# A change to a kernel

A Trainium2 kernel in Tile. Each change is traced through the code before it is run; then its result is given, and at the end why.

## The reference

~~~python
import numpy as np
import jax
import jax.numpy as jnp
def _softmax(x, axis=-1):
    return jax.nn.softmax(x, axis=axis)
def _gelu(x):
    return jax.nn.gelu(x, approximate=True)
def _silu(x):
    return jax.nn.silu(x)
def _sigmoid(x):
    return jax.nn.sigmoid(x)
def _layernorm(x, axis=-1, eps=1e-05):
    m = jnp.mean(x, axis=axis, keepdims=True)
    v = jnp.var(x, axis=axis, keepdims=True)
    return (x - m) / jnp.sqrt(v + eps)
def _scatter_add(tgt, idx, src, axis=0):
    return tgt.at[idx].add(src)
def _segment_sum(src, seg, n):
    return jax.ops.segment_sum(src, seg, n)
kernel_name = 'mk_gnn_resnorm_d1_gnn_r8_0426aa'
def setup_inputs(seed: int=0):
    np.random.seed(seed)
    _w = jnp.asarray
    def _rec_inputs():
        import jax
        import jax.numpy as jnp
        _gk = jax.random.key(seed)
        x = -0.0009044 + 1 * jax.random.normal(jax.random.fold_in(_gk, 1), (12500, 64), jnp.float32)
        src = jax.random.randint(jax.random.fold_in(_gk, 2), (200000,), 0, 12500, jnp.int32)
        dst = jnp.minimum((12500 * jax.random.uniform(jax.random.fold_in(_gk, 3), (200000,)) ** 2.0).astype(jnp.int32), 99999)
        _o = jnp.argsort(dst, stable=True)
        src = src[_o]
        dst = dst[_o]
        edge_attr_64 = 0.000189758 + 1.00013 * jax.random.normal(jax.random.fold_in(_gk, 11), (200000, 64), jnp.float32)
        edge_weight1 = jax.random.uniform(jax.random.fold_in(_gk, 13), (200000, 1), jnp.float32, 0.0, 4.99999)
        return (x, src, dst, edge_attr_64, edge_weight1)
    x, src, dst, edge_attr_64, edge_weight1 = _rec_inputs()
    def _L0_gnn_setup():
        import jax, jax.numpy as jnp
        import numpy as np
        N_NODES = 3125
        N_EDGES = 100000
        NODE = 64
        EDGE = 64
        CUTOFF = 5.0
        def ssp(x):
            return jax.nn.softplus(x) - jnp.log(2.0)
        key = jax.random.key(seed)
        ks = jax.random.split(key, 12)
        s = 0.1
        return {'node_state': jax.random.normal(ks[0], (N_NODES, NODE), dtype=jnp.float32), 'edges': jax.random.randint(ks[1], (N_EDGES, 2), 0, N_NODES, dtype=jnp.int64 if jax.config.jax_enable_x64 else jnp.int32), 'edge_state': jax.random.normal(ks[2], (N_EDGES, EDGE), dtype=jnp.float32), 'edges_distance': jax.random.uniform(ks[3], (N_EDGES, 1), dtype=jnp.float32) * CUTOFF, 'We1': jax.random.normal(ks[4], (EDGE, NODE), dtype=jnp.float32) * s, 'be1': jnp.zeros((NODE,), dtype=jnp.float32), 'We2': jax.random.normal(ks[5], (NODE, NODE), dtype=jnp.float32) * s, 'be2': jnp.zeros((NODE,), dtype=jnp.float32), 'Wn1': jax.random.normal(ks[6], (2 * NODE, 2 * NODE), dtype=jnp.float32) * s, 'bn1': jnp.zeros((2 * NODE,), dtype=jnp.float32), 'Wn2': jax.random.normal(ks[7], (2 * NODE, NODE), dtype=jnp.float32) * s, 'bn2': jnp.zeros((NODE,), dtype=jnp.float32), 'Ws1': jax.random.normal(ks[8], (NODE, NODE), dtype=jnp.float32) * s, 'bs1': jnp.zeros((NODE,), dtype=jnp.float32), 'Ws2': jax.random.normal(ks[9], (NODE, NODE), dtype=jnp.float32) * s, 'bs2': jnp.zeros((NODE,), dtype=jnp.float32)}
    _L0_gnn_all = _L0_gnn_setup()
    _L0_gnn_in = {k: v for k, v in _L0_gnn_all.items() if k in ('We1', 'be1', 'We2', 'be2', 'Wn1', 'bn1', 'Wn2', 'bn2', 'Ws1', 'bs1', 'Ws2', 'bs2')}
    del _L0_gnn_all
    return {'x': x, 'src': src, 'dst': dst, 'edge_attr_64': edge_attr_64, 'edge_weight1': edge_weight1, 'L0_gnn_We1': _L0_gnn_in['We1'], 'L0_gnn_be1': _L0_gnn_in['be1'], 'L0_gnn_We2': _L0_gnn_in['We2'], 'L0_gnn_be2': _L0_gnn_in['be2'], 'L0_gnn_Wn1': _L0_gnn_in['Wn1'], 'L0_gnn_bn1': _L0_gnn_in['bn1'], 'L0_gnn_Wn2': _L0_gnn_in['Wn2'], 'L0_gnn_bn2': _L0_gnn_in['bn2'], 'L0_gnn_Ws1': _L0_gnn_in['Ws1'], 'L0_gnn_bs1': _L0_gnn_in['bs1'], 'L0_gnn_Ws2': _L0_gnn_in['Ws2'], 'L0_gnn_bs2': _L0_gnn_in['bs2']}
def reference(x, src, dst, edge_attr_64, edge_weight1, L0_gnn_We1, L0_gnn_be1, L0_gnn_We2, L0_gnn_be2, L0_gnn_Wn1, L0_gnn_bn1, L0_gnn_Wn2, L0_gnn_bn2, L0_gnn_Ws1, L0_gnn_bs1, L0_gnn_Ws2, L0_gnn_bs2):
    import jax
    import jax.numpy as jnp
    def _L0_gnn_ref(node_state, edges, edge_state, edges_distance, We1, be1, We2, be2, Wn1, bn1, Wn2, bn2, Ws1, bs1, Ws2, bs2):
        import jax, jax.numpy as jnp
        import numpy as np
        N_NODES = 3125
        N_EDGES = 100000
        NODE = 64
        EDGE = 64
        CUTOFF = 5.0
        def ssp(x):
            return jax.nn.softplus(x) - jnp.log(2.0)
        num_edges = edges.shape[0]
        nodes = node_state[edges].reshape(num_edges, -1)
        gates = ssp(edge_state @ We1 + be1) @ We2 + be2
        soft_cutoff = 1.0 - jax.nn.sigmoid(5.0 * (edges_distance - (CUTOFF - 1.5)))
        gates = gates * soft_cutoff
        h = ssp(nodes @ Wn1 + bn1) @ Wn2 + bn2
        messages = h * gates
        message_sum = jnp.zeros_like(node_state).at[edges[:, 1]].add(messages)
        new_state = node_state + (ssp(message_sum @ Ws1 + bs1) @ Ws2 + bs2)
        return new_state
    edge_index_t = jnp.stack([src, dst], axis=1)
    x = _layernorm(x + _L0_gnn_ref(x, edge_index_t, edge_attr_64, edge_weight1, L0_gnn_We1, L0_gnn_be1, L0_gnn_We2, L0_gnn_be2, L0_gnn_Wn1, L0_gnn_bn1, L0_gnn_Wn2, L0_gnn_bn2, L0_gnn_Ws1, L0_gnn_bs1, L0_gnn_Ws2, L0_gnn_bs2), axis=-1)
    return x
_drawn_inputs = setup_inputs
def setup_inputs(seed=0):
    import zlib
    import numpy as np
    out = dict(_drawn_inputs(seed))
    spreads = {'L0_gnn_be1': (0.0, 0.1),
     'L0_gnn_be2': (0.0, 0.1),
     'L0_gnn_bn1': (0.0, 0.402),
     'L0_gnn_bn2': (0.0, 0.1),
     'L0_gnn_bs1': (0.0, 0.367),
     'L0_gnn_bs2': (0.0, 0.1)}
    factors = {}
    for name, (base, spread) in spreads.items():
        noise = np.random.default_rng([zlib.crc32(name.encode()), seed]).standard_normal(out[name].shape)
        drawn = base * np.exp(spread * noise) if base else spread * noise
        out[name] = jnp.asarray(drawn.astype(out[name].dtype))
    for name, factor in factors.items():
        out[name] = (out[name] * factor).astype(out[name].dtype)
    return out
~~~

## The kernel

This version passes the check below.

~~~python
from contextlib import ExitStack
from itertools import zip_longest
from math import ceil, sqrt
import concourse.bass as bass
import concourse.tile as tile
from concourse import mybir
from concourse._compat import with_exitstack
F32 = mybir.dt.float32
BF16 = mybir.dt.bfloat16
I32 = mybir.dt.int32
AF = mybir.ActivationFunctionType
OP = mybir.AluOpType
AX = mybir.AxisListType
PSUM = bass.MemoryType.PSUM
DRAM = bass.MemoryType.DRAM
DVE = mybir.EngineType.DVE
SP = mybir.EngineType.SP
P = 128
D = 64
HE = 256
GE = 2 * HE
W = 42
DW = D + W
PIECES = 3
NB = 512
K = 4
AHEAD = 20
LOADS = 5
MARGIN = 3
CUTOFF = 5.0
EPS = 1e-5
LN2 = 0.6931471805599453
BIG = 30.0
def block_steps(N, NG):
    return [ceil(NG * sqrt(min(1.0, (b + 1) * NB / N))) + MARGIN for b in range(-(-N // NB))]
@with_exitstack
def gnn_resnorm_kernel(ctx: ExitStack, tc: tile.TileContext, a: dict, out: bass.AP):
    nc = tc.nc
    x = a["x"]
    N = x.shape[0]
    NG = a["eT"].shape[1]
    NR = a["dst_h"].shape[1]
    NH = 2 * NG
    NCH = a["xT"].shape[1]
    NBL = -(-N // NB)
    WIDE = max(NBL * NB, N - 1 + W)
    assert NCH * P >= N - 1 + W and NR * P >= NH
    REST = LOADS + 2
    const = ctx.enter_context(tc.tile_pool(name="const", bufs=1))
    dram = ctx.enter_context(tc.tile_pool(name="dram", bufs=1, space=DRAM))
    loads = ctx.enter_context(tc.tile_pool(name="loads", bufs=LOADS + 2))
    work = ctx.enter_context(tc.tile_pool(name="work", bufs=2))
    psum = ctx.enter_context(tc.tile_pool(name="psum", bufs=2, space=PSUM))
    def z_tile():
        return psum.tile([P, 2, NB], F32, name="z")
    def gh_tile():
        return psum.tile([P, NB], F32, name="gh")
    low_d = dram.tile([NR, P], F32, name="low_d")
    row_d = dram.tile([PIECES, 4 * D], BF16, name="row_d")
    table = dram.tile([P * NCH, 2 * D], F32, name="table")
    src_i = const.tile([P, NG, K], I32, name="src_i")
    rel = const.tile([P, NG, K], F32, name="rel")
    cut = const.tile([P, NG, K], F32, name="cut")
    base_i = const.tile([1, NR * P], I32, name="base_i")
    far_i = const.tile([1, 1], I32, name="far_i")
    sums = const.tile([P, WIDE], F32, name="sums")
    sizes = {"ident": P, "least": NR, "wnb": 2 * D, "iota": K * W, "we1": 2 * D, "we2": 2 * D, "wn2": D,
             "ws1": 4 * D, "ws2": 2 * D, "bs1": 1}
    consts = const.tile([P, sum(sizes.values())], F32, name="consts")
    packed, at = {}, 0
    for name, n in sizes.items():
        packed[name] = consts[:, at : at + n]
        at += n
    FIRST = P + NR + 2 * D
    ident, least, wn2 = packed["ident"], packed["least"], packed["wn2"]
    wnb = packed["wnb"][: D + 1, :]
    iota = packed["iota"].rearrange("p (k w) -> p k w", k=K)
    we1, we2, ws2 = (packed[name].rearrange("p (h d) -> p h d", h=2) for name in ("we1", "we2", "ws2"))
    ws1 = packed["ws1"].rearrange("p (q o d) -> p q o d", q=2, o=2)
    one = const.tile([P, 1], F32, name="one")
    half = const.tile([P, 1], F32, name="half")
    ones3 = const.tile([PIECES, HE], BF16, name="ones3")
    be3 = const.tile([PIECES, 2, D], BF16, name="be3")
    row3 = const.tile([PIECES, 2, K, D], BF16, name="row3")
    rs3 = const.tile([PIECES, K, D], BF16, name="rs3")
    wns = const.tile([DW, REST, 2, 2 * D], F32, name="wns")
    xgs, eTs = {}, {}
    def gather(g):
        xg = loads.tile([P, K, P], F32, name="xg", bufs=AHEAD + 4)
        for k in range(K):
            nc.gpsimd.indirect_dma_start(
                out=xg[:, k, :D], out_offset=None, in_=x,
                in_offset=bass.IndirectOffsetOnAxis(ap=src_i[:, g, k : k + 1], axis=0))
        xgs[g] = xg
    def load(g):
        eTs[g] = loads.tile([P, HE], F32, name="eT")
        nc.sync.dma_start(eTs[g], a["eT"][:, g, :])
        for h in range(2):
            base = nc.values_load(base_i[0:1, 2 * g + h : 2 * g + h + 1], engines=[SP], min_val=0, max_val=N - 1,
                                  skip_runtime_bounds_check_because="it was clamped to these bounds")
            nc.sync.dma_start(wns[D:DW, g % REST, h, :], table[bass.ds(base, W), :])
    xTs, zs, us, ss, ghs, hs, msgs, scs = ({} for _ in range(8))
    def onehot(g):
        nc.vector.tensor_tensor(xgs[g][:, :, D:DW], iota, rel[:, g, :].to_broadcast([P, K, W]), OP.is_equal)
    def transposes(g):
        tx = psum.tile([DW, K, P], F32, name="tx", bufs=1)
        for k in range(K):
            nc.tensor.transpose(tx[:, k, :], xgs[g][:, k, :DW], ident)
        xTs[g] = tx
    def xcopy(g):
        xT = work.tile([DW, K, P], F32, name="xT")
        nc.scalar.copy(xT, xTs[g])
        xTs[g] = xT.rearrange("f (t h) e -> f h t e", h=2)
    def layer1_edge(g):
        zs[g] = z_tile()
        nc.tensor.matmul(zs[g][:, 0, :HE], be3.rearrange("q h d -> q (h d)"), ones3, start=True, stop=False,
                         skip_group_check=True)
        nc.tensor.matmul(zs[g][:, 0, :HE], we1.rearrange("a h d -> a (h d)"), eTs[g], start=False, stop=True,
                         skip_group_check=True)
    def layer1_node(g, h):
        zn = zs[g][:, h, HE * (1 - h) : HE * (2 - h)]
        nc.tensor.matmul(zn, wns[:, g % REST, h, :], xTs[g][:, h], start=True, stop=True, skip_group_check=True)
    def z_of(g):
        return zs[g].rearrange("p b e -> p (b e)")[:, : 3 * HE]
    def exps(g):
        us[g] = work.tile([P, 3 * HE], F32, name="u")
        nc.scalar.activation(us[g], z_of(g), AF.Exp)
    def logs(g):
        nc.scalar.activation(us[g], us[g], AF.Ln, bias=one)
    def softplus(g):
        ss[g] = work.tile([P, 3, 2, P], F32, name="s", bufs=3)
        nc.vector.scalar_tensor_tensor(ss[g].rearrange("p i t e -> p (i t e)"), us[g], BIG, z_of(g), OP.min, OP.max)
    def layer2_edge(g):
        gh = gh_tile()
        v = gh.rearrange("p (i t h d) -> p i t h d", i=2, t=2, h=2)
        nc.tensor.matmul(gh, ones3[:, :P], row3.rearrange("q i k d -> q (i k d)"), start=True, stop=False,
                         skip_group_check=True)
        for t in range(2):
            nc.tensor.matmul(v[:, 0, t], ss[g][:, 0, t, :], we2, start=False, stop=False, skip_group_check=True)
        ghs[g] = gh.rearrange("p (i k d) -> p i k d", i=2, k=K)
    def layer2_node(g, h):
        for t in range(2):
            nc.tensor.matmul(ghs[g][:, 1, 2 * t + h, :], ss[g][:, 1 + h, t, :], wn2, start=False,
                             stop=h == 1 and t == 1, skip_group_check=True)
    def hcut(g):
        hs[g] = work.tile([P, K, D], F32, name="h")
        nc.vector.tensor_mul(hs[g], ghs[g][:, 1], cut[:, g, :].to_broadcast([P, K, D]))
    def message(g):
        msgs[g] = work.tile([P, K, D], F32, name="msg")
        nc.vector.tensor_mul(msgs[g], ghs[g][:, 0], hs[g])
    def scatter(g):
        sc = psum.tile([P, 2 * W], F32, name="sc", bufs=1)
        for t in range(2):
            nc.tensor.matmul(sc, msgs[g][:, 2 * t : 2 * t + 2, :].rearrange("p h f -> p (h f)"),
                             xgs[g][:, 2 * t : 2 * t + 2, D:DW], start=t == 0, stop=t == 1)
        scs[g] = sc
    def window(g):
        for h in range(2):
            base = nc.values_load(base_i[0:1, 2 * g + h : 2 * g + h + 1], engines=[DVE], min_val=0, max_val=N - 1,
                                  skip_runtime_bounds_check_because="it was clamped to these bounds")
            part = sums[h * D : (h + 1) * D, bass.ds(base, W)]
            nc.vector.tensor_add(part, part, scs[g][h * D : (h + 1) * D, h * W : (h + 1) * W])
    def node_block(b, pool):
        left = N - b * NB
        nq = min(2, -(-left // HE))
        p = min(P, left // 2)
        assert left >= NB or (nq == 1 and left % 2 == 0)
        t = {}
        rows = slice(b * NB, b * NB + nq * p * 2)
        def tile3(name):
            return pool.tile([P, 2, 2, D], F32, name=name, bufs=2)[:p, :nq]
        def small(name):
            return pool.tile([P, 2, 2], F32, name=name, bufs=2)[:p, :nq]
        def hidden(z):
            t["z"] = z[:, 1, HE:]
            for q in range(2):
                nc.tensor.matmul(t["z"], ws1[:, q].rearrange("f o d -> f (o d)"),
                                 sums[:, b * NB + q * HE : b * NB + (q + 1) * HE], start=q == 0, stop=q == 1,
                                 skip_group_check=True)
        def clamp():
            t["y"] = tile3("y")
            nc.sync.dma_start(t["y"], x[rows, :].rearrange("(q p k) d -> p q k d", q=nq, k=2))
            t["l"], t["zb"] = (pool.tile([P, HE], F32, name=name, bufs=2) for name in ("l_s", "zb"))
            nc.vector.tensor_scalar(t["zb"], t["z"], packed["bs1"], None, OP.add)
            nc.vector.tensor_scalar(t["l"], t["zb"], BIG, None, OP.min)
        def logs():
            nc.scalar.activation(t["l"], t["l"], AF.Exp)
            nc.scalar.activation(t["l"], t["l"], AF.Ln, bias=half, scale=0.5)
        def ssp():
            nc.vector.scalar_tensor_tensor(t["l"], t["zb"], -LN2, t["l"], OP.add, OP.max)
        def layer2(z):
            slots = t["l"].rearrange("f (p k) -> f k p", k=2)
            t["u"] = z[:p, 1, HE:].rearrange("p (q k d) -> p q k d", q=2, k=2)
            nc.tensor.matmul(z[:p, 1, HE:], ones3[:, :p], rs3.rearrange("q k d -> q (k d)"), start=True,
                             stop=False, skip_group_check=True)
            for k in range(2):
                nc.tensor.matmul(t["u"][:, :, k, :], slots[:, k, :p], ws2, start=False, stop=k == 1,
                                 skip_group_check=True)
        def center():
            nc.vector.scalar_tensor_tensor(t["y"], t["y"], 2.0, t["u"][:, :nq], OP.mult, OP.add)
            mean = small("mean")
            nc.vector.tensor_reduce(mean, t["y"], AX.X, OP.add)
            nc.vector.tensor_scalar(mean, mean, 1.0 / D, None, OP.mult)
            nc.vector.tensor_sub(t["y"], t["y"], mean.to_broadcast([p, nq, 2, D]))
        def square():
            t["y2"] = tile3("y2")
            nc.scalar.activation(t["y2"], t["y"], AF.Square)
        def variance():
            t["v"] = small("var")
            nc.vector.tensor_reduce(t["v"], t["y2"], AX.X, OP.add)
            nc.vector.tensor_scalar(t["v"], t["v"], 1.0 / D, EPS, OP.mult, OP.add)
        def root():
            t["r"] = small("rstd")
            nc.scalar.activation(t["r"], t["v"], AF.Ln)
            nc.scalar.activation(t["r"], t["r"], AF.Exp, scale=-0.5)
        def store():
            v, r = t["v"], t["r"]
            nc.vector.tensor_mul(v, v, r)
            nc.vector.tensor_mul(v, v, r)
            nc.vector.tensor_scalar(v, v, -0.5, 1.5, OP.mult, OP.add)
            nc.vector.tensor_mul(r, r, v)
            nc.vector.tensor_mul(t["y"], t["y"], r.to_broadcast([p, nq, 2, D]))
            nc.sync.dma_start(out[rows, :].rearrange("(q p k) d -> p q k d", q=nq, k=2), t["y"])
        def then(f, g):
            def both():
                f()
                g()
            return both
        return [(hidden, clamp), (None, then(logs, ssp)), (layer2, center), (None, then(square, variance)),
                (None, then(root, store))]
    def node_part(part):
        if part[0]:
            part[0](z_tile())
        part[1]()
    with tc.manual_schedule():
        cols = a["src_l"].rearrange("p (g k) -> p g k", k=K)
        nc.sync.dma_start(src_i[:, :AHEAD, :], cols[:, :AHEAD, :])
        nc.sync.dma_start(src_i[:, AHEAD:, :], cols[:, AHEAD:, :])
        with tc.tile_pool(name="prep", bufs=1) as prep:
            dst_h = prep.tile([P, NR, HE], I32, name="dst_h")
            nc.sync.dma_start(dst_h, a["dst_h"])
            nc.scalar.dma_start(consts[:, :FIRST], a["consts"][:, :FIRST])
            PARTS = 7
            assert NCH % (2 * PARTS) == 0 and K < NCH // (2 * PARTS) <= 2 * K and NCH * P <= WIDE
            CP = NCH // PARTS
            xT = sums[: D + 1, : NCH * P].rearrange("d (c p) -> d c p", p=P)
            def load_x(i):
                nc.sync.dma_start(xT[:, i * CP : (i + 1) * CP, :], a["xT"][:, i * CP : (i + 1) * CP, :])
            for i in range(3):
                load_x(i)
            dist = cut.rearrange("p g k -> p (g k)")
            nc.sync.dma_start(dist, a["dist_l"])
            dst_i = rel.bitcast(I32)
            nc.sync.dma_start(dst_i.rearrange("p g k -> p (g k)"), a["dst_l"])
            for g in range(min(AHEAD, NG)):
                gather(g)
            nc.vector.memset(one, 1.0)
            nc.vector.memset(half, 0.5)
            nc.vector.memset(ones3, 1.0)
            nln2 = prep.tile([P, 1], F32, name="nln2")
            nc.vector.memset(nln2, -LN2)
            brow = prep.tile([1, 4, D], F32, name="brow")
            nc.scalar.dma_start(brow.rearrange("o i d -> o (i d)"), a["biases"])
            nc.scalar.dma_start(consts[:, FIRST:], a["consts"][:, FIRST:])
            nc.scalar.dma_start(wns[:D].rearrange("f r h o -> f (r h) o"),
                                a["Wn1"][:D, :].rearrange("f (r o) -> f r o", r=1).to_broadcast([D, 2 * REST, 2 * D]))
            dst_f = dst_h.bitcast(F32)
            nc.vector.tensor_copy(dst_f, dst_h)
            low = prep.tile([P, NR], F32, name="low")
            nc.vector.tensor_reduce(low, dst_f, AX.X, OP.min)
            nc.vector.tensor_scalar(low, low, 0.0, float(N - 1), OP.max, OP.min)
            ps = gh_tile()
            nc.tensor.transpose(ps[:NR, :P], low, ident)
            lowT = prep.tile([NR, P], F32, name="lowT")
            nc.vector.tensor_copy(lowT, ps[:NR, :P])
            nc.scalar.dma_start(low_d, lowT)
            base_b = prep.tile([P, NR * P], F32, name="base_b")
            nc.scalar.dma_start(base_b, low_d.rearrange("r p -> (r p)").partition_broadcast(P))
            high = prep.tile([P, NR], F32, name="high")
            nc.vector.tensor_reduce(high, dst_f, AX.X, OP.max)
            nc.vector.tensor_sub(high, high, low)
            nc.vector.tensor_scalar(high, high, float(1 - W), None, OP.add)
            early = prep.tile([P, NR], F32, name="early")
            nc.vector.tensor_sub(early, least, low)
            nc.vector.tensor_max(high, high, early)
            span = prep.tile([P, 1], F32, name="span")
            nc.vector.tensor_reduce(span, high, AX.X, OP.max)
            ps = gh_tile()
            nc.tensor.transpose(ps[:1, :P], span, ident)
            far = prep.tile([1, 1], F32, name="far")
            nc.vector.tensor_reduce(far, ps[:1, :P], AX.X, OP.max)
            nc.vector.tensor_scalar(far_i, far, 0.0, None, OP.is_gt)
            ps = gh_tile()
            for i, w in enumerate((we2[:D, 0, :], wn2)):
                n = w.shape[0]
                nc.tensor.matmul(ps[:1, i * D : (i + 1) * D], nln2[:n], w, start=True, stop=True)
            nc.vector.tensor_add(brow[:, 1:3, :], brow[:, 1:3, :], ps[:1, : 2 * D].rearrange("o (i d) -> o i d", d=D))
            pieces = prep.tile([1, PIECES, 4 * D], BF16, name="pieces")
            rest = brow.rearrange("o i d -> o (i d)")
            for q in range(PIECES):
                nc.vector.tensor_copy(pieces[:, q, :], rest)
                if q < PIECES - 1:
                    nc.vector.tensor_sub(rest, rest, pieces[:, q, :])
            nc.scalar.dma_start(row_d.rearrange("(o q) f -> o q f", o=1), pieces)
            rows = prep.tile([PIECES, 4, D], BF16, name="rows")
            nc.scalar.dma_start(rows.rearrange("q i d -> q (i d)"), row_d)
            for i in range(3, PARTS):
                load_x(i)
            nc.vector.tensor_scalar(dist, dist, CUTOFF - 1.5, 5.0, OP.subtract, OP.mult)
            nc.scalar.activation(dist, dist, AF.Sigmoid)
            nc.scalar.preload_act_table_set("natural_log_exp_and_others")
            nc.vector.tensor_scalar(dist, dist, -1.0, 1.0, OP.mult, OP.add)
            by_node = table.rearrange("(p c) f -> p c f", c=NCH)
            for i in range(PARTS):
                for c in range(i * CP, (i + 1) * CP, CP // 2):
                    m = CP // 2
                    ps = z_tile().rearrange("p b (k f) -> p (b k) f", k=K)
                    for k in range(m):
                        nc.tensor.matmul(ps[:, k, :], xT[:, c + k, :], wnb, start=True, stop=True)
                    tb = prep.tile([P, m, 2 * D], F32, name="tb", bufs=6)
                    nc.scalar.copy(tb[:, :K, :], ps[:, :K, :])
                    nc.vector.tensor_copy(tb[:, K:, :], ps[:, K:m, :])
                    nc.sync.dma_start(by_node[:, c : c + m], tb)
                    nc.vector.memset(sums[:, c * P : WIDE if c + m == NCH else (c + m) * P], 0.0)
                if i == 1:
                    nc.vector.tensor_copy(base_i, base_b[:1])
                    for k in range(2):
                        nc.vector.tensor_copy(be3[:, k, :], rows[:, 0, :])
                    for k in range(K):
                        nc.vector.tensor_copy(row3[:, :, k, :], rows[:, 1:3, :])
                        nc.vector.tensor_copy(rs3[:, k, :], rows[:, 3, :])
                if i == 2:
                    nc.vector.tensor_copy(rel, dst_i)
                    for t in range(2):
                        r = rel[:, :, 2 * t : 2 * t + 2]
                        nc.vector.tensor_sub(r, r, base_b[:, :NH].rearrange("p (g h) -> p g h", h=2))
        with tc.tile_pool(name="finish", bufs=1) as finish:
            steps = block_steps(N, NG)
            todo = []
            for i in range(-4, NG + 2):
                def at(f, g, *more):
                    if 0 <= g < NG:
                        f(g, *more)
                part = todo.pop(0) if todo and i + 1 < NG else None
                if i == -4:
                    for g in range(LOADS - 4):
                        load(g)
                at(load, i + LOADS)
                if i > 0:
                    at(gather, i + AHEAD - 1)
                at(layer2_edge, i - 1)
                at(layer1_edge, i + 1)
                if part and part[0]:
                    part[0](zs[i + 1])
                at(layer1_node, i + 1, 0)
                at(layer1_node, i + 1, 1)
                at(transposes, i + 2)
                at(layer2_node, i - 1, 0)
                at(layer2_node, i - 1, 1)
                at(scatter, i - 2)
                at(xcopy, i + 2)
                at(exps, i + 1)
                at(logs, i + 1)
                at(hcut, i - 1)
                at(message, i - 1)
                at(window, i - 2)
                at(onehot, i + 4)
                at(softplus, i + 1)
                if part:
                    part[1]()
                for b, step in enumerate(steps):
                    if step == i:
                        todo += node_block(b, finish)
            for parts in zip_longest(todo, *[node_block(b, finish) for b, step in enumerate(steps) if step > NG + 1]):
                for part in parts:
                    if part:
                        node_part(part)
    far = nc.values_load(far_i[0:1, 0:1], min_val=0, max_val=1,
                         skip_runtime_bounds_check_because="a comparison's result")
    with tc.If(far > 0), tc.tile_pool(name="outside", bufs=1) as o:
        iota_n = o.tile([P, NB], F32, name="iota_n")
        nc.gpsimd.iota(iota_n, pattern=[[1, NB]], base=0, channel_multiplier=0,
                       allow_small_or_imprecise_dtypes=True)
        wn1 = o.tile([P, 2 * D], F32, name="wn1")
        nc.sync.dma_start(wn1, a["Wn1"])
        bnc = o.tile([P, 1], F32, name="bnc")
        nc.sync.dma_start(bnc, a["bn1"].rearrange("(f o) -> f o", o=1))
        with tc.For_i(0, NG, 1) as g:
            index = [o.tile([P, K], I32, name=f"index{i}") for i in range(2)]
            nc.vector.tensor_copy(index[0], src_i[:, bass.ds(g, 1), :].rearrange("p o k -> p (o k)"))
            nc.sync.dma_start(index[1], a["dst_l"][:, bass.ds(g * K, K)])
            away = o.tile([P, K], F32, name="away")
            nc.vector.tensor_scalar(away, rel[:, bass.ds(g, 1), :].rearrange("p o k -> p (o k)"), float(W), None,
                                    OP.is_ge)
            cutg = o.tile([P, K], F32, name="cutg")
            nc.vector.tensor_copy(cutg, cut[:, bass.ds(g, 1), :].rearrange("p o k -> p (o k)"))
            nc.vector.tensor_mul(away, away, cutg)
            to = o.tile([P, K], F32, name="to")
            nc.vector.tensor_copy(to, index[1])
            e = o.tile([P, HE], F32, name="e")
            nc.sync.dma_start(e, a["eT"][:, bass.ds(g, 1), :].rearrange("p o e -> p (o e)"))
            xg = o.tile([P, K, 2, D], F32, name="xg2")
            for k in range(K):
                for i in range(2):
                    nc.gpsimd.indirect_dma_start(
                        out=xg[:, k, i, :], out_offset=None, in_=x,
                        in_offset=bass.IndirectOffsetOnAxis(ap=index[i][:, k : k + 1], axis=0))
            z = z_tile()
            for k in range(K):
                nc.tensor.transpose(z[:, 0, k * P : (k + 1) * P], xg[:, k].rearrange("p i d -> p (i d)"), ident)
            xT = o.tile([P, NB], F32, name="xT2")
            nc.vector.tensor_copy(xT, z[:, 0, :])
            z = z_tile()
            nc.tensor.matmul(z[:, 1, :HE], be3.rearrange("q h d -> q (h d)"), ones3, start=True, stop=False,
                             skip_group_check=True)
            nc.tensor.matmul(z[:, 1, :HE], we1.rearrange("a h d -> a (h d)"), e, start=False, stop=True,
                             skip_group_check=True)
            nc.tensor.matmul(z[:, 0, :], wn1, xT, start=True, stop=True)
            zf = o.tile([P, 3 * HE], F32, name="zf")
            nc.vector.tensor_scalar(zf[:, :NB], z[:, 0, :], bnc, None, OP.add)
            nc.vector.tensor_copy(zf[:, NB:], z[:, 1, :HE])
            s = o.tile([P, 3 * HE], F32, name="s2")
            nc.scalar.activation(s, zf, AF.Exp)
            nc.scalar.activation(s, s, AF.Ln, bias=one)
            nc.vector.scalar_tensor_tensor(s, s, BIG, zf, OP.min, OP.max)
            gh = gh_tile()
            v = gh.rearrange("p (i k d) -> p i k d", i=2, k=K)
            nc.tensor.matmul(gh, ones3[:, :P], row3.rearrange("q i k d -> q (i k d)"), start=True, stop=False,
                             skip_group_check=True)
            for t in range(2):
                nc.tensor.matmul(v[:, 0, 2 * t : 2 * t + 2, :], s[:, NB + t * P : NB + (t + 1) * P], we2,
                                 start=False, stop=False, skip_group_check=True)
            for k in range(K):
                nc.tensor.matmul(v[:, 1, k, :], s[:, k * P : (k + 1) * P], wn2, start=False, stop=k == K - 1,
                                 skip_group_check=True)
            h = o.tile([P, K, D], F32, name="h2")
            nc.vector.tensor_mul(h, v[:, 1], away.to_broadcast([P, K, D]))
            msg = o.tile([P, K, D], F32, name="msg2")
            nc.vector.tensor_mul(msg, v[:, 0], h)
            for b in range(NBL):
                oh = o.tile([P, K, NB], F32, name="oh2")
                ps = gh_tile()
                for k in range(K):
                    nc.vector.tensor_scalar(oh[:, k, :], iota_n, to[:, k : k + 1], None, OP.is_equal)
                    nc.tensor.matmul(ps[:D], msg[:, k, :], oh[:, k, :], start=k == 0, stop=k == K - 1)
                part = sums[:D, b * NB : (b + 1) * NB]
                nc.vector.tensor_add(part, part, ps[:D])
                nc.vector.tensor_scalar(to, to, float(-NB), None, OP.add)
        for b in range(NBL):
            for part in node_block(b, o):
                node_part(part)
def layouts(inputs):
    import numpy as np
    x = np.asarray(inputs["x"])
    src, dst = (np.asarray(inputs[n]) for n in ("src", "dst"))
    dist = np.asarray(inputs["edge_weight1"])[:, 0]
    edge = np.asarray(inputs["edge_attr_64"])
    N, E = x.shape[0], src.shape[0]
    NG = -(-E // GE)
    NR = -(-2 * NG // P)
    NCH = -(-(N - 1 + W) // P)
    def padded(v, n, fill):
        return np.concatenate([v, np.full((n - v.shape[0],) + v.shape[1:], fill, v.dtype)])
    def lanes(v, fill):
        v = padded(v, NG * GE, fill).reshape(NG, 2, 2, P)
        return np.ascontiguousarray(v.transpose(3, 0, 2, 1).reshape(P, NG * K))
    out = {"x": np.ascontiguousarray(x)}
    out["src_l"] = lanes(src, 0)
    out["dst_l"] = lanes(dst, dst[-1])
    out["dist_l"] = lanes(dist, 1e6)
    out["dst_h"] = np.ascontiguousarray(padded(dst, NR * P * HE, dst[-1]).reshape(NR, P, HE).transpose(1, 0, 2))
    e = padded(edge, NG * GE, 0.0).reshape(NG, 2, HE, D)
    out["eT"] = np.ascontiguousarray(e.transpose(1, 3, 0, 2).reshape(2 * D, NG, HE))
    t = padded(x, NCH * P, 0.0).reshape(P, NCH, D).transpose(2, 1, 0)
    out["xT"] = np.ascontiguousarray(np.concatenate([t, np.ones_like(t[:1])]))
    steps = block_steps(N, NG)
    least = np.zeros(NR * P, np.float32)
    for b, step in enumerate(steps):
        least[2 * (step - 1) : 2 * NG] = (b + 1) * NB
    w = {n: np.asarray(inputs[f"L0_gnn_{n}"]) for n in ("We1", "We2", "Ws1", "Ws2", "Wn1", "Wn2")}
    b = {n: np.asarray(inputs[f"L0_gnn_{n}"]) for n in ("be1", "be2", "bn1", "bn2", "bs1", "bs2")}
    def twice(v):
        t = np.zeros((2, v.shape[0], 2, v.shape[1]), np.float32)
        t[0, :, 0], t[1, :, 1] = v, v
        return t.reshape(2 * v.shape[0], 2 * v.shape[1])
    lower = np.zeros((P, 2 * D), np.float32)
    lower[:D], lower[D] = w["Wn1"][D:], b["bn1"]
    sides = np.zeros((2, D, 2, 2, D), np.float32)
    sides[:, :, 0, 0], sides[:, :, 1, 1] = w["Ws1"], w["Ws1"]
    out["consts"] = np.concatenate([
        np.eye(P, dtype=np.float32), least.reshape(NR, P).T, lower,
        np.tile(np.arange(W, dtype=np.float32), (P, K)), twice(w["We1"]), twice(w["We2"]), w["Wn2"],
        sides.reshape(P, 4 * D), twice(w["Ws2"]), np.tile(b["bs1"], 2)[:, None]], axis=1)
    out["biases"] = np.concatenate([b[n] for n in ("be1", "be2", "bn2", "bs2")])[None]
    out["Wn1"], out["bn1"] = np.ascontiguousarray(w["Wn1"]), b["bn1"]
    return out
def kernel(**inputs):
    import concourse.bacc as bacc
    from concourse.bass_utils import run_bass_kernel_spmd
    nc = bacc.Bacc("TRN2", target_bir_lowering=False, num_devices=1)
    arrays, args = {}, {}
    for name, v in layouts(inputs).items():
        arrays[f"in_{name}"] = v
        args[name] = nc.dram_tensor(f"in_{name}", v.shape, mybir.dt.from_np(v.dtype), kind="ExternalInput").ap()
    out = nc.dram_tensor("out", inputs["x"].shape, F32, kind="ExternalOutput").ap()
    with tile.TileContext(nc) as tc:
        gnn_resnorm_kernel(tc, args, out)
    r = run_bass_kernel_spmd(nc, [arrays], core_ids=[0])
    return r.results[0]["out"]
~~~

## The check

Each version is built for the chip and then run in the instruction-level simulator with its race detector on. The run must end, and the outputs must be finite and agree with the reference within bounds. A version can fail by a data race, a semaphore race, a deadlock, NaN or inf, wrong values, a read of memory that it has not written, or a refusal by the build. The simulator fills memory that was never written with NaN and refuses most reads of bytes that still belong to an earlier tile. Tile gives a tile its slot at its first write; tiles of one tag take their slots in the order in which the code first writes them, while other ready work may be reordered; a deadlock over slots is found when the kernel is built. The race detector takes semaphore waits and drains, with what follows from them, as order. Queue order serves between TensorE's matmuls and transposes, except in the row-tile case below; on another engine it does not order a compute instruction's write after an earlier compute instruction's read, whatever the distance. It also counts as data races, when nothing orders them, two engines on one PSUM bank and 32-partition quadrant, reads included; two matmuls from different row tiles of one tiling mode into one bank and quadrant; and two Pool instructions in which different Q7 cores both read or both write the same 16 partitions, the cores being counted from each operand's start partition. A wait on an engine's compute instruction covers its earlier compute instructions. Most reads of SBUF or PSUM bytes last written under another tensor's name are refused, padding included.

## Change 1, to the kernel above

~~~diff
--- before.py
+++ after.py
@@ -26,13 +26,24 @@
 K = 4
 AHEAD = 20
 LOADS = 5
-MARGIN = 3
+SPREADS = 5
 CUTOFF = 5.0
 EPS = 1e-5
 LN2 = 0.6931471805599453
 BIG = 30.0
+def node_blocks(N):
+    rest = N - NB
+    first = rest % NB
+    assert rest > 0 and first % 2 == 0 and first <= HE
+    sizes = ([first] if first else []) + [NB] * (rest // NB) + [HE, HE]
+    return [(sum(sizes[:i]), n) for i, n in enumerate(sizes)]
 def block_steps(N, NG):
-    return [ceil(NG * sqrt(min(1.0, (b + 1) * NB / N))) + MARGIN for b in range(-(-N // NB))]
+    steps = []
+    for at, n in node_blocks(N):
+        share = sqrt(min(1.0, (at + n) / N))
+        spread = sqrt(share * (1.0 - share) / (NG * GE))
+        steps.append(ceil(NG * (share + SPREADS * spread)))
+    return steps
 @with_exitstack
 def gnn_resnorm_kernel(ctx: ExitStack, tc: tile.TileContext, a: dict, out: bass.AP):
     nc = tc.nc
@@ -122,14 +133,18 @@
         nc.tensor.matmul(zn, wns[:, g % REST, h, :], xTs[g][:, h], start=True, stop=True, skip_group_check=True)
     def z_of(g):
         return zs[g].rearrange("p b e -> p (b e)")[:, : 3 * HE]
-    def exps(g):
-        us[g] = work.tile([P, 3 * HE], F32, name="u")
-        nc.scalar.activation(us[g], z_of(g), AF.Exp)
-    def logs(g):
-        nc.scalar.activation(us[g], us[g], AF.Ln, bias=one)
-    def softplus(g):
-        ss[g] = work.tile([P, 3, 2, P], F32, name="s", bufs=3)
-        nc.vector.scalar_tensor_tensor(ss[g].rearrange("p i t e -> p (i t e)"), us[g], BIG, z_of(g), OP.min, OP.max)
+    every, edge, node = slice(0, 3 * HE), slice(0, HE), slice(HE, 3 * HE)
+    def exps(g, part=every):
+        if part.start == 0:
+            us[g] = work.tile([P, 3 * HE], F32, name="u")
+        nc.scalar.activation(us[g][:, part], z_of(g)[:, part], AF.Exp)
+    def logs(g, part=every):
+        nc.scalar.activation(us[g][:, part], us[g][:, part], AF.Ln, bias=one)
+    def softplus(g, part=every):
+        if part.start == 0:
+            ss[g] = work.tile([P, 3, 2, P], F32, name="s", bufs=3)
+        nc.vector.scalar_tensor_tensor(ss[g].rearrange("p i t e -> p (i t e)")[:, part], us[g][:, part], BIG,
+                                       z_of(g)[:, part], OP.min, OP.max)
     def layer2_edge(g):
         gh = gh_tile()
         v = gh.rearrange("p (i t h d) -> p i t h d", i=2, t=2, h=2)
@@ -160,29 +175,27 @@
                                   skip_runtime_bounds_check_because="it was clamped to these bounds")
             part = sums[h * D : (h + 1) * D, bass.ds(base, W)]
             nc.vector.tensor_add(part, part, scs[g][h * D : (h + 1) * D, h * W : (h + 1) * W])
-    def node_block(b, pool):
-        left = N - b * NB
-        nq = min(2, -(-left // HE))
-        p = min(P, left // 2)
-        assert left >= NB or (nq == 1 and left % 2 == 0)
+    def node_block(first, n, pool):
+        nq = -(-n // HE)
+        p = min(P, n // 2)
         t = {}
-        rows = slice(b * NB, b * NB + nq * p * 2)
+        rows = slice(first, first + n)
         def tile3(name):
             return pool.tile([P, 2, 2, D], F32, name=name, bufs=2)[:p, :nq]
         def small(name):
             return pool.tile([P, 2, 2], F32, name=name, bufs=2)[:p, :nq]
         def hidden(z):
             t["z"] = z[:, 1, HE:]
-            for q in range(2):
+            for q in range(nq):
                 nc.tensor.matmul(t["z"], ws1[:, q].rearrange("f o d -> f (o d)"),
-                                 sums[:, b * NB + q * HE : b * NB + (q + 1) * HE], start=q == 0, stop=q == 1,
+                                 sums[:, first + q * HE : first + (q + 1) * HE], start=q == 0, stop=q == nq - 1,
                                  skip_group_check=True)
         def clamp():
             t["y"] = tile3("y")
             nc.sync.dma_start(t["y"], x[rows, :].rearrange("(q p k) d -> p q k d", q=nq, k=2))
             t["l"], t["zb"] = (pool.tile([P, HE], F32, name=name, bufs=2) for name in ("l_s", "zb"))
+            nc.vector.tensor_scalar(t["l"], t["z"], packed["bs1"], BIG, OP.add, OP.min)
             nc.vector.tensor_scalar(t["zb"], t["z"], packed["bs1"], None, OP.add)
-            nc.vector.tensor_scalar(t["l"], t["zb"], BIG, None, OP.min)
         def logs():
             nc.scalar.activation(t["l"], t["l"], AF.Exp)
             nc.scalar.activation(t["l"], t["l"], AF.Ln, bias=half, scale=0.5)
@@ -200,8 +213,7 @@
             nc.vector.scalar_tensor_tensor(t["y"], t["y"], 2.0, t["u"][:, :nq], OP.mult, OP.add)
             mean = small("mean")
             nc.vector.tensor_reduce(mean, t["y"], AX.X, OP.add)
-            nc.vector.tensor_scalar(mean, mean, 1.0 / D, None, OP.mult)
-            nc.vector.tensor_sub(t["y"], t["y"], mean.to_broadcast([p, nq, 2, D]))
+            nc.vector.scalar_tensor_tensor(t["y"], mean.to_broadcast([p, nq, 2, D]), -1.0 / D, t["y"], OP.mult, OP.add)
         def square():
             t["y2"] = tile3("y2")
             nc.scalar.activation(t["y2"], t["y"], AF.Square)
@@ -216,9 +228,8 @@
         def store():
             v, r = t["v"], t["r"]
             nc.vector.tensor_mul(v, v, r)
-            nc.vector.tensor_mul(v, v, r)
-            nc.vector.tensor_scalar(v, v, -0.5, 1.5, OP.mult, OP.add)
-            nc.vector.tensor_mul(r, r, v)
+            nc.vector.scalar_tensor_tensor(v, v, -0.5, r, OP.mult, OP.mult)
+            nc.vector.scalar_tensor_tensor(r, v, 1.5, r, OP.add, OP.mult)
             nc.vector.tensor_mul(t["y"], t["y"], r.to_broadcast([p, nq, 2, D]))
             nc.sync.dma_start(out[rows, :].rearrange("(q p k) d -> p q k d", q=nq, k=2), t["y"])
         def then(f, g):
@@ -335,43 +346,65 @@
                         r = rel[:, :, 2 * t : 2 * t + 2]
                         nc.vector.tensor_sub(r, r, base_b[:, :NH].rearrange("p (g h) -> p g h", h=2))
         with tc.tile_pool(name="finish", bufs=1) as finish:
-            steps = block_steps(N, NG)
+            blocks = list(zip(node_blocks(N), block_steps(N, NG)))
+            last = NG - 1
             todo = []
-            for i in range(-4, NG + 2):
-                def at(f, g, *more):
-                    if 0 <= g < NG:
-                        f(g, *more)
-                part = todo.pop(0) if todo and i + 1 < NG else None
-                if i == -4:
-                    for g in range(LOADS - 4):
-                        load(g)
+            def at(f, g, *more):
+                if 0 <= g < NG:
+                    f(g, *more)
+            for g in range(LOADS - 2):
+                load(g)
+            for i in range(-2, NG + 1):
+                part = todo.pop(0) if todo else None
                 at(load, i + LOADS)
                 if i > 0:
                     at(gather, i + AHEAD - 1)
-                at(layer2_edge, i - 1)
-                at(layer1_edge, i + 1)
-                if part and part[0]:
-                    part[0](zs[i + 1])
-                at(layer1_node, i + 1, 0)
-                at(layer1_node, i + 1, 1)
+                ending = i + 2 >= last
+                if i < last - 1:
+                    at(layer1_edge, i + 1)
+                    if part and part[0] and not ending:
+                        part[0](zs[i + 1])
+                    at(layer1_node, i + 1, 0)
+                    at(layer1_node, i + 1, 1)
                 at(transposes, i + 2)
-                at(layer2_node, i - 1, 0)
-                at(layer2_node, i - 1, 1)
-                at(scatter, i - 2)
-                at(xcopy, i + 2)
-                at(exps, i + 1)
-                at(logs, i + 1)
-                at(hcut, i - 1)
-                at(message, i - 1)
-                at(window, i - 2)
+                if i + 2 == last:
+                    exps(last - 1)
+                    xcopy(last)
+                    layer1_edge(last)
+                at(layer2_edge, i)
+                if i + 2 == last:
+                    layer1_node(last, 0)
+                    layer1_node(last, 1)
+                at(layer2_node, i, 0)
+                at(layer2_node, i, 1)
+                at(scatter, i - 1)
+                if i + 2 == last:
+                    logs(last - 1)
+                    for some in (edge, node):
+                        exps(last, some)
+                        logs(last, some)
+                elif i + 1 < last:
+                    at(exps, i + 1)
+                    at(logs, i + 1)
+                    at(xcopy, i + 2)
+                at(hcut, i)
+                at(message, i)
+                if i + 1 < last:
+                    at(softplus, i + 1)
+                at(window, i - 1)
                 at(onehot, i + 4)
-                at(softplus, i + 1)
+                if i + 2 == last:
+                    softplus(last, edge)
+                    softplus(last, node)
                 if part:
-                    part[1]()
-                for b, step in enumerate(steps):
-                    if step == i:
-                        todo += node_block(b, finish)
-            for parts in zip_longest(todo, *[node_block(b, finish) for b, step in enumerate(steps) if step > NG + 1]):
+                    if ending:
+                        node_part(part)
+                    else:
+                        part[1]()
+                for block, step in blocks:
+                    if step == i and i < last:
+                        todo += node_block(*block, finish)
+            for parts in zip_longest(todo, *[node_block(*block, finish) for block, step in blocks if step >= last]):
                 for part in parts:
                     if part:
                         node_part(part)
@@ -446,8 +479,8 @@
                 part = sums[:D, b * NB : (b + 1) * NB]
                 nc.vector.tensor_add(part, part, ps[:D])
                 nc.vector.tensor_scalar(to, to, float(-NB), None, OP.add)
-        for b in range(NBL):
-            for part in node_block(b, o):
+        for block in node_blocks(N):
+            for part in node_block(*block, o):
                 node_part(part)
 def layouts(inputs):
     import numpy as np
@@ -475,8 +508,8 @@
     out["xT"] = np.ascontiguousarray(np.concatenate([t, np.ones_like(t[:1])]))
     steps = block_steps(N, NG)
     least = np.zeros(NR * P, np.float32)
-    for b, step in enumerate(steps):
-        least[2 * (step - 1) : 2 * NG] = (b + 1) * NB
+    for (at, n), step in zip(node_blocks(N), steps):
+        least[2 * step : 2 * NG] = at + n
     w = {n: np.asarray(inputs[f"L0_gnn_{n}"]) for n in ("We1", "We2", "Ws1", "Ws2", "Wn1", "Wn2")}
     b = {n: np.asarray(inputs[f"L0_gnn_{n}"]) for n in ("be1", "be2", "bn1", "bn2", "bs1", "bs2")}
     def twice(v):
~~~

### Trace

1. Hunks in order.
 - `MARGIN` becomes `SPREADS`; `node_blocks` and a new `block_steps` set the block list and start steps.
 - `exps`, `logs`, `softplus` take a column slice; tags `u`, `s`, PSUM tag `z`.
 - `node_block(first, n, pool)`: new rows, `nq`, `p`; `hidden` runs `nq` matmuls into `z[:, 1, HE:]`.
 - `clamp`: `l` now comes straight from PSUM `t["z"]`.
 - `center` and `store`: fused vector operations on `mean`, `y`, `v`, `r`.
 - Main loop: range -2..NG, stages shifted, special order for the last group; tags `xg`, `tx`, `xT`, `z`, `gh`, `sc`, `eT`, slots of `wns`.
 - Fallback loops over `node_blocks`; `least` starts at `2 * step`.

2. Block list. N = 12500, so `rest` = 11988 and `first` = 11988 - 23*512 = 212, even and at most 256. Sizes are 212, 23 times 512, 256, 256, summing to 12500. Starts run 0, 212, ..., 11988, 12244. The blocks' widest read of `sums` ends at 12500, inside WIDE = 12800. Every row is stored once.

3. Steps. NG = ceil(200000/512) = 391 and `last` = 390. For at+n = 11988 the share is 0.9793, five spreads add 0.0016, and the step is 384. For 12244: 0.9897 + 0.0011 times 391 gives 388. For 12500 the spread is 0 and the step 391. Does a block start before its sums are complete? A block queued at i = step follows `at(window, i - 1)`, so windows 0..step-1 are issued, and its first part is taken at step+1 at the earliest, there ahead of that trip's `window`. `least[2 * step : 2 * NG] = at + n` demands exactly that groups from `step` on start at or above at+n, else `far` is raised and the fallback redoes all blocks. The two agree.

4. Block of 212: `nq` = 1, `p` = 106. `hidden` issues one matmul, start and stop both true, over `sums[:, 0:256]`. `sides` gives q = 0 only output half o = 0, so partitions 64..127 of `t["z"]` get exact zeros, not stale data. Columns 212..255 are partial but finite, and `slots[:, k, :p]` uses only 212 slots. `u[:, :nq]` and the row rearrangement match 212 = 1*106*2. For 256, `p` = 128 and `nq` = 1 likewise hold.

5. Vector fusions. `tensor_scalar(t["l"], t["z"], packed["bs1"], BIG, OP.add, OP.min)` has one PSUM input and a [P,1] SBUF scalar; it equals the old pair. `center` computes mean*(-1/64) + y, the same value. `store`: v becomes v*r, then -0.5*v*r, then r = (v + 1.5)*r, the same Newton step. No operand is illegal here.

6. End of the loop, i = 388 (`i + 2 == last`). PE issues layer 1 for 389, transposes(390), layer1_edge(390), layer2_edge(388), layer1_node(390), layer2_node(388), scatter(387). Does `z` of 390 deadlock with two slots? It takes the slot of z(388), whose readers, `softplus(388)` among them, were issued at i = 387. `u`(390) takes that of u(388), read by the same softplus. `s`(390) replaces s(387), read in layer2 at 387. `tx` of 390 follows xcopy(389), issued at 387. Every release precedes its claim.

7. Split of the last group: `softplus(last, edge)` reads bank 0 of z on VectorE while ScalarE's `exps(last, node)` reads bank 0 columns 256..511. The Trainium skill's PSUM page counts even two reads in one bank and quadrant as a collision. The `exps` is issued earlier, and the tile framework orders any two engines on one bank within a tensor, so the softplus waits. Node parts near the end: at i = 388 and 389 only parts without a PSUM half run; at 390 the hidden part of block 12244 goes through `node_part` with a fresh z. That closes too.

8. Start of the loop, first trips by hand. Before it, `for g in range(LOADS - 2): load(g)` gives loads 0, 1, 2; i = -2 loads 3, i = -1 loads 4. Slots `g % 7` are 0..4, none overwritten early. `gather` 0..19 were issued in the prep section, and i = 1 gathers 20.

9. The trip i = -2 in issue order: `at(transposes, i + 2)` is transposes(0). It reads `xgs[g][:, k, :DW]`, columns 0..105 of each of 4 rows. Who writes them? `gather` writes `out=xg[:, k, :D]`, columns 0..63. Columns 64..105 are written only by `onehot`: `nc.vector.tensor_tensor(xgs[g][:, :, D:DW], iota, ...)`. Is onehot(0) issued anywhere before? The sole call is `at(onehot, i + 4)`. With the old range beginning at -4 it ran for 0 at i = -4 and for 1 at i = -3. With `for i in range(-2, NG + 1)` its first call is onehot(2), at i = -2. The prologue now holds only `load(g)`; the prep section has no `onehot`. So onehot(0) and onehot(1) are never issued.

10. Following it: could another writer fill those columns? `xg` has `bufs=AHEAD + 4` = 24 slots in pool `loads`, opened before `prep`. Tiles 0 and 1 are the first users of slots 0 and 1, and no memset touches them. Columns 64..105 of tiles 0 and 1 are therefore never written under any name. transposes(0) reads them on PE at i = -2, transposes(1) at i = -1, and `scatter(0)` at i = 1 reads `xgs[g][..., D:DW]` as its moving operand. The bytes hold the NaN fill. The first event is the transpose reading unwritten bytes.

11. Middle trip, i = 100: onehot(104) is written two trips before transposes(104) at i = 102; from group 2 on the order holds. The fault is confined to groups 0 and 1, but both always run.

12. Weighing: the block list, steps, slot reuse, bank order and fused arithmetic close. The missing one-hot of groups 0 and 1 is certain on every schedule and is met at the very first transpose. The forecast is a read of never-written memory; the same bytes being NaN makes a NaN report the nearest alternative name for it.

Verdict before the run: it reads memory that it has not written, or goes out of bounds (chance of passing: 2 in 100).

### Result

The version produced NaN or inf.

~~~text
NonfiniteError: tx_656 has 21504 nan elements, 39.62264150943396%
~~~

## Trying a fix

Steps 9 and 10 found this: `onehot(0)` is never issued. `tx` holds 106 * 4 * 128 = 54272 elements; columns 64 to 105 give 42 * 4 * 128 = 21504 of them, 39.62 percent, the message's NaN count. Group 1 lacks it too; the prologue must supply both.

~~~diff
--- before.py
+++ after.py
@@ -355,4 +355,6 @@
             for g in range(LOADS - 2):
                 load(g)
+            for g in range(2):
+                onehot(g)
             for i in range(-2, NG + 1):
                 part = todo.pop(0) if todo else None
~~~

`onehot` now runs for groups 0 and 1 in the prologue, after `rel` and the first 20 gathers, and for 2 to 390 in the loop, once each. No tile or slot is added. The first NaN hid everything after it, chiefly the split of the last group and the 212-row block, which this run reaches for the first time; recounting their slots and order shows no conflict, so a pass is likely. Chance of passing: 88 in 100.

The patched version passed the check.

The run confirms the patch: with `onehot(0)` and `onehot(1)` in the prologue the whole version passes, though it was not run on a chip. It cures the fault by writing the missing columns, and gives up no part of the change. The split of the last group and the 212-row block passed only together with the rest; no hunk was tested alone. The prologue is not the only possible place: a loop that begins at -4 again, with the prologue's loads cut to match, would also issue both one-hots.

## Why change 1 failed

The deciding rule is that a tile column must be written before it is read; it comes from the code together with the simulator's NaN fill. In the passing kernel the trips at -4 and -3 kept it by making the one-hots of groups 0 and 1.

By the code a chip is harmed too (not run): leftover bytes would stand in for the one-hot in `transposes` and `scatter`, giving wrong sums for two groups.

The trace in hindsight. Step 9 decided it, and step 10 excluded another writer. The failing run settles how the unwritten read shows: the simulator let the transpose run and reported the NaN it left in `tx`, the outcome that step 12 called the nearest alternative name. The forecast in step 12 and the verdict therefore had the place right and the kind of report wrong. The patched version keeps the block list, the steps, the split softplus and the fused arithmetic, so its pass agrees with what steps 2 to 7 concluded, under this check.

To carry over. When a software-pipelined loop's first trip moves, list for each stage the first group it now handles. Where that group is above 0, as it is 2 for `i + 4` here, the groups below it must be issued before their first reader, in the prologue or elsewhere ahead of it. A kept offset alone is no fault: `transposes` keeps `i + 2` and still begins at group 0.
